# A change to a kernel

A Trainium2 kernel in raw Bass. Each change is traced through the code before it is run; then its result is given, and at the end why.

## The inputs

From the reference program:

~~~python
kernel_name = 'mk_seq_preln_d1_jaxref_r4_5ad24f'
_drawn_inputs = setup_inputs
def setup_inputs(seed: int=0):
    np.random.seed(seed)
    _w = jnp.asarray
    def _L0_attn_setup():
        import jax, jax.numpy as jnp
        import numpy as np
        EMB = 256
        HEADS = 16
        key = jax.random.key(seed)
        ks = jax.random.split(key, 6)
        s = 1.0 / np.sqrt(EMB)
        x = jax.random.normal(ks[0], (2, 512, EMB), dtype=jnp.float32)
        Wk = jax.random.normal(ks[1], (EMB, EMB), dtype=jnp.float32) * s
        Wq = jax.random.normal(ks[2], (EMB, EMB), dtype=jnp.float32) * s
        Wv = jax.random.normal(ks[3], (EMB, EMB), dtype=jnp.float32) * s
        Wo = jax.random.normal(ks[4], (EMB, EMB), dtype=jnp.float32) * s
        bo = jax.random.normal(ks[5], (EMB,), dtype=jnp.float32) * s
        return {'x': x, 'Wk': Wk, 'Wq': Wq, 'Wv': Wv, 'Wo': Wo, 'bo': bo}
    _L0_attn_in = _L0_attn_setup()
    def _L0_ffn_setup():
        import jax, jax.numpy as jnp
        import numpy as np
        B, T, D = (4, 512, 256)
        H, DH, E, SEL = (8, 64, 5, 2)
        def _topk_mask(logits, k):
            _, idx = jax.lax.top_k(logits, k)
            return jnp.sum(jax.nn.one_hot(idx, logits.shape[-1], dtype=logits.dtype), axis=-2)
        key = jax.random.key(seed)
        ks = jax.random.split(key, 7)
        s = 0.02
        x = jax.random.normal(ks[0], (B, T, D), dtype=jnp.float32)
        Wq = jax.random.normal(ks[1], (D, H * DH), dtype=jnp.float32) * s
        Wk = jax.random.normal(ks[2], (D, H * DH), dtype=jnp.float32) * s
        Ws = jax.random.normal(ks[3], (D, H * E), dtype=jnp.float32) * s
        Wd = jax.random.normal(ks[4], (D, H * E), dtype=jnp.float32) * s
        Wv = jax.random.normal(ks[5], (E, D, DH), dtype=jnp.float32) * s
        Wo = jax.random.normal(ks[6], (E, DH, D), dtype=jnp.float32) * s
        return {'x': x, 'Wq': Wq, 'Wk': Wk, 'Ws': Ws, 'Wd': Wd, 'Wv': Wv, 'Wo': Wo}
    _L0_ffn_in = _L0_ffn_setup()
    _d = {'L0_attn_x': _L0_attn_in['x'], 'L0_attn_Wk': _L0_attn_in['Wk'], 'L0_attn_Wq': _L0_attn_in['Wq'], 'L0_attn_Wv': _L0_attn_in['Wv'], 'L0_attn_Wo': _L0_attn_in['Wo'], 'L0_attn_bo': _L0_attn_in['bo'], 'L0_ffn_Wq': _L0_ffn_in['Wq'], 'L0_ffn_Wk': _L0_ffn_in['Wk'], 'L0_ffn_Ws': _L0_ffn_in['Ws'], 'L0_ffn_Wd': _L0_ffn_in['Wd'], 'L0_ffn_Wv': _L0_ffn_in['Wv'], 'L0_ffn_Wo': _L0_ffn_in['Wo']}
    _x0 = _d['L0_attn_x']
    _d['L0_attn_x'] = jax.random.normal(jax.random.fold_in(jax.random.key(seed), 1), (32, 512, 256), dtype=_x0.dtype)
    del _x0
    return _d
def setup_inputs(seed=0):
    import zlib
    import numpy as np
    out = dict(_drawn_inputs(seed))
    spreads = {}
    factors = {'L0_attn_Wk': 2.908,
     'L0_attn_Wq': 2.859,
     'L0_ffn_Wq': 8.0,
     'L0_ffn_Wk': 8.0,
     'L0_ffn_Ws': 6.204,
     'L0_ffn_Wd': 5.668,
     'L0_ffn_Wv': 2.857,
     'L0_ffn_Wo': 2.765}
    for name, (base, spread) in spreads.items():
        noise = np.random.default_rng([zlib.crc32(name.encode()), seed]).standard_normal(out[name].shape)
        drawn = base * np.exp(spread * noise) if base else spread * noise
        out[name] = jnp.asarray(drawn.astype(out[name].dtype))
    for name, factor in factors.items():
        out[name] = (out[name] * factor).astype(out[name].dtype)
    return out
~~~

## The kernel

This version passes the check below. Parts that the changes do not touch are left out, as marked.

~~~python
from contextlib import ExitStack
import numpy as np
import concourse.bass as bass
from concourse import mybir
NB, T, D = 32, 512, 256
F32, BF, F32R = mybir.dt.float32, mybir.dt.bfloat16, mybir.dt.float32r
ALU, ACT, AX = mybir.AluOpType, mybir.ActivationFunctionType, mybir.AxisListType
A_FROM, E_FROM, V_FROM = 0, 6, 7
F_FROM, X_FROM, U_FROM = 30, 35, 36
MIX, MIX_MORE = (33, 37, 40, 43), (34, 38, 42, 43)
PERIOD, FIRST, BEYOND = 16, -20, 64
SPLIT = -4
PLACE = {
# ... lines 14 to 21 left out
    "tu": [(54, 1), (54, 1), (54, 2)],
# ... lines 23 to 45 left out
        self.e, self.seen = e, {}
    def wait_ge(self, sem, value):
        if value > self.seen.get(sem, 0):
            self.e.wait_ge(sem, value)
            self.seen[sem] = value
class Count(dict):
    def __missing__(self, key):
        return 0
    def up(self, key):
        self[key] += 1
        return self[key]
def program(nc, t):
    nb = t["nb"]
    ctx = ExitStack()
    with ctx:
# ... lines 61 to 89 left out
        ks = sb("ks", [128, 8, 512], F32R)
        v32 = sb("v32", [128, 2, 4, 16, 17])
        mxa = sb("mxa", [128, 2, 16])
        mrow = sb("mrow", [16, 128], F32R)
        pa = sb("pa", [128, 3, 1024])
        t1 = sb("t1", [128, 512])
        rca = sb("rca", [128, 16])
        comb = sb("comb", [128, 512])
        ont = sb("ont", [128, 2, 512])
        xf = sb("xf", [128, 2, 2, 512], F32R)
        xg = sb("xg", [128, 4, 400])
        base = sb("base", [128, 64, 5])
        cmp = sb("cmp", [128, 4, 64, 4], BF)
        rank = sb("rank", [128, 64, 5])
        mask = sb("mask", [128, 2, 4, 2, 8, 5])
        sg = sb("sg", [128, 4, 8, 5])
        wvx = sb("wvx", [128, 4, 8, 5])
        vh = sb("vh", [128, 4, 4, 64])
        ff = sb("ff", [128, 3, 2, 512])
        fh = sb("fh", [128, 2, 2, 512], F32R)
        mxf = sb("mxf", [128, 2, 8])
# ... lines 111 to 117 left out
        w2 = sb("w2", [128, 4, 2, 5])
        pu = sb("pu", [128, 640])
        uu = sb("uu", [128, 4, 320])
        ut = sb("ut", [128, 3, 512])
        ots = sb("ots", [128, 4, 128])
        pmax = ctx.enter_context(nc.psum_tensor("pmax", [128, 1024], F32))
        pexp = ctx.enter_context(nc.psum_tensor("pexp", [128, 1024], F32))
        oa = ctx.enter_context(nc.psum_tensor("oa", [128, 512], F32))
        of = ctx.enter_context(nc.psum_tensor("of", [128, 512], F32))
        bank = [ctx.enter_context(nc.psum_tensor(f"bank{i}", [128, 512], F32)) for i in range(2)]
        parts = dram("parts", [2, 2, 2, 2, 128, 512], F32)
        rows_a = dram("rows_a", [2, 16, 128], F32)
        rows_f = dram("rows_f", [2, 8, 128], F32)
        m = {n: sem(n) for n in (
# ... lines 132 to 138 stand in the diff
            return d // PERIOD if d % PERIOD == 0 and 0 <= d < PERIOD * nb else None
        def within(q, first, n):
            for k in range(n):
                if (b := at(q, first + k)) is not None:
                    return b, k
            return None, 0
        def due(q, s, name, i):
            r, slot = PLACE[name][i]
            return at(q, r) if slot == s else None
        def spot(name, i):
            r, slot = PLACE[name][i]
            return r + slot // 2
        def rows(b):
            return xa[:, b % 3, :, :]
        triples = range(FIRST, PERIOD * (nb - 1) + BEYOND)
        def sync_program(e):
# ... lines 155 to 165 left out
            def store(b):
                w.wait_ge(m["resf"], 4 * (b + 1))
                if b:
                    w.wait_ge(m["out"], 16 * b)
                e.dma_start(t["out"][b].rearrange("(c p) n -> p c n", p=128), rows(b)).then_inc(m["out"], 16)
            def parts_out(b, k4):
                k = 4 * b + k4
                c, z = divmod(k4, 2)
                w.wait_ge(m["lo"], k + 1)
                if k:
                    w.wait_ge(m["pw"], 16 * k)
                if b >= 2:
                    w.wait_ge(m[f"pi{c}"], 128 * (b - 1))
                e.dma_start(parts[b % 2, c, z].rearrange("s p n -> p s n"),
# ... lines 180 to 186 stand in the diff
                dst = (qs, ks)[z]
                for g in range(2):
                    both, high = ((0, 32), (16, 0))[z]
                    e.dma_start(dst[64 * g + both:64 * g + both + 32, 4 * c:4 * c + 4, :].bitcast(F32),
                                src[g]).then_inc(m[f"pi{c}"], 16)
                    e.dma_start(dst[64 * g + high:64 * g + high + 16, 4 * c:4 * c + 4, :].bitcast(F32),
                                src[g, 0:16]).then_inc(m[f"pi{c}"], 16)
            def maxima_out(b, j):
                k = 4 * b + j
                w.wait_ge(m["ml"], k + 1)
                if k:
                    w.wait_ge(m["mw"], 16 * k)
                if k >= 2:
# ... lines 200 to 220 left out
            def expert_maxima_in(b, p):
                pair = 4 * b + p
                w.wait_ge(m["fw"], 16 * (pair + 1))
                w.wait_ge(m["init"], 1)
# ... lines 225 to 231 left out
            for q in triples:
# ... lines 233 to 238 left out
                        ("wv", wv[:, :, :], t["wv"].rearrange("(c p) n -> p c n", p=128)),
                        ("wo", wo[:, :, :], t["wo"].rearrange("(c p) n -> p c n", p=128)),
                        ("bo", bo[:, :], t["bo"]),
                        ("fq", ff[:, 0, :, :], t["fq"].rearrange("(c p) n -> p c n", p=128)),
                        ("fk", ff[:, 1, :, :], t["fk"].rearrange("(c p) n -> p c n", p=128)),
                        ("fg", ff[:, 2, :, 0:400], t["fg"].rearrange("(c p) n -> p c n", p=128)),
                        ("fo", fo[:, 0:2, :], t["fo"][0:256, :].rearrange("(c p) n -> p c n", p=128)),
                        ("fo", fo[0:64, 2, :], t["fo"][256:320, :]),
                    ]:
                        e.dma_start(dst, src).then_inc(m["w_" + name], 16)
                for j in range(4):
                    if (b := at(q, spot("mx", j))) is not None:
                        maxima_out(b, j)
# ... lines 252 to 258 stand in the diff
                    parts_in(b, 1, 0)
                    parts_in(b, 1, 1)
                for j in range(4):
                    if (b := at(q, spot("mx", j))) is not None:
                        maxima_in(b, j)
                for p in range(4):
                    if (b := at(q, spot("fmx", p))) is not None:
                        expert_maxima_in(b, p)
# ... lines 267 to 272 stand in the diff
                    load_again(b)
                if q > FIRST and (b := at(q, -20)) is not None:
                    load(b)
            for name in m:
                if name.startswith("w_"):
                    w.wait_ge(m[name], 32 if name == "w_fo" else 16)
            w.wait_ge(m["x"], 16 * nb)
            for i in range(3):
                if i < nb:
                    w.wait_ge(m[f"xr{i}"], 16 * len(range(i, nb, 3)))
            w.wait_ge(m["pw"], 16 * 4 * nb)
            w.wait_ge(m["pi0"], 128 * nb)
            w.wait_ge(m["pi1"], 128 * nb)
            w.wait_ge(m["mw"], 16 * 4 * nb)
            w.wait_ge(m["mr"], 32 * 4 * nb)
            w.wait_ge(m["fw"], 16 * 4 * nb)
            w.wait_ge(m["fr"], 32 * 4 * nb)
            w.wait_ge(m["out"], 16 * nb)
        def tensor_program(e):
# ... lines 292 to 305 left out
            def project(b, k4):
                c, z = divmod(k4, 2)
                w.wait_ge(m["w_wk" if z else "w_wq"], 16)
                w.wait_ge(m["xt"], 2 * (b + 1))
                bk = take(BANK["pj", k4], ("lo", 4 * b + k4 + 1))
# ... lines 311 to 314 left out
            def scores_max(b, i, qc):
                w.wait_ge(m[f"pi{i // 4}"], 128 * (b + 1))
                ps = take("max", ("mxa", 32 * b + 4 * i + qc + 1))
                for g in range(2):
                    r = e.matmul(ps[:, 512 * g:512 * g + 512], qs[64 * g:64 * g + 48, i, 128 * qc:128 * qc + 128],
                                 ks[64 * g:64 * g + 48, i, :], start=True, stop=True)
                r.then_inc(m["am"], 1)
            def transpose_max(b, j):
                w.wait_ge(m["mxa"], 32 * b + 8 * j + 8)
                bk = take(BANK["mx", j], ("ml", 4 * b + j + 1))
                e.transpose(bk[0:16, 0:128], mxa[:, (4 * b + j) % 2, :], ident[:, :]).then_inc(m["mt"], 1)
            def values(b, i2):
                w.wait_ge(m["w_wv"], 16)
                w.wait_ge(m["xt"], 2 * (b + 1))
                bk = take(BANK["v", i2], ("vev", 2 * b + i2 + 1))
                for i in range(2):
                    for f in range(2):
                        tc = 2 * i2 + i
                        r = e.matmul(bk[:, 256 * i:256 * i + 256], xt[:, f, 128 * tc:128 * tc + 128], wv[:, f, :],
                                     start=(f == 0), stop=(f == 1))
# ... lines 335 to 341 stand in the diff
                    r = e.matmul(ps[:, 512 * g:512 * g + 512], ks[64 * g:64 * g + 49, i, 128 * kc:128 * kc + 128],
                                 qs[64 * g:64 * g + 49, i, :], start=True, stop=True)
                r.then_inc(m["ae"], 1)
            def attend(b, j, kc):
# ... lines 346 to 352 stand in the diff
                for h in range(4):
                    r = e.matmul(oa[32 * h:32 * h + 17, :], v32[:, b % 2, kc, 4 * j + h, :],
                                 pa[:, (step + h // 2) % 3, 512 * (h % 2):512 * (h % 2) + 512],
                                 start=(kc == 0), stop=(kc == 3))
                r.then_inc(m["apv"], 1)
            def out_project(b, i2):
                w.wait_ge(m["w_wo"], 16)
                w.wait_ge(m["ont"], 2 * (b + 1))
                bk = take(BANK["wo", i2], ("resa", 2 * b + i2 + 1))
                for i in range(2):
                    for f in range(2):
                        tc = 2 * i2 + i
                        r = e.matmul(bk[:, 256 * i:256 * i + 256], ont[:, f, 128 * tc:128 * tc + 128], wo[:, f, :],
                                     start=(f == 0), stop=(f == 1))
                r.then_inc(m["wo"], 1)
            def transpose_n(b, f):
                w.wait_ge(m["nf"], b + 1)
                bk = take(BANK["tn", f], ("xfl", 2 * b + f + 1))
# ... lines 371 to 373 left out
            def gates(b, i):
                w.wait_ge(m["wlo"], 3)
                w.wait_ge(m["xfl"], 2 * (b + 1))
                bk = take(BANK["gates", i], ("cmp", 4 * b + i + 1))
# ... lines 378 to 382 left out
            def front(b, k8):
                p, z = divmod(k8, 2)
                w.wait_ge(m["wlo"], 3)
                w.wait_ge(m["xfl"], 2 * (b + 1))
# ... lines 387 to 392 left out
            def expert_max(b, p, qc):
                pair, B = 4 * b + p, p % 2
                w.wait_ge(m["fhi"], 2 * pair + 2)
                ps = take("max", ("mxf", 4 * pair + qc + 1))
# ... lines 397 to 400 left out
            def transpose_expert_max(b, p):
                pair = 4 * b + p
                w.wait_ge(m["mxf"], 4 * pair + 4)
                bk = take(BANK["fmx", p], ("mfr", pair + 1))
                e.transpose(bk[0:8, 0:128], mxf[:, pair % 2, :], ident[:, :]).then_inc(m["ft"], 1)
            def expert_exp(b, p, kc):
                pair = 4 * b + p
                w.wait_ge(m["ff"], 2 * pair + 2)
                w.wait_ge(m["init"], 1)
                w.wait_ge(m["fr"], 32 * (pair + 1))
                ps = take("exp", ("exf", 4 * pair + kc + 1))
                for u in range(2):
                    e.matmul(ps[:, 512 * u:512 * u + 512], ff[64 * u:64 * u + 64, pair % 3, 1, 128 * kc:128 * kc + 128],
                             ff[64 * u:64 * u + 64, pair % 3, 0, :], start=True, stop=False)
                for u in range(2):
                    r = e.matmul(ps[:, 512 * u:512 * u + 512], sel[64 * u:64 * u + 64, :],
                                 shift[64 * u:64 * u + 64, pair % 2, :], start=False, stop=True)
                r.then_inc(m["fe"], 1)
            def expert_attend(b, p, kc):
# ... lines 420 to 426 stand in the diff
                    for c in range(2):
                        r = e.matmul(of[64 * u + 32 * c:64 * u + 32 * c + 32, :],
                                     vh[:, kc, 2 * (p % 2) + u, 32 * c:32 * c + 32],
                                     pf[:, step % 3, 512 * u:512 * u + 512], start=(kc == 0), stop=(kc == 3))
                r.then_inc(m["fpv"], 1)
            def expert_sums(b, p):
                pair = 4 * b + p
                w.wait_ge(m["sum"], 4 * (pair + 1))
                w.wait_ge(m["exf"], 4 * pair + 4)
                w.wait_ge(m["init"], 1)
                bk = take(BANK["sums", p], ("ssb", pair + 1))
                for a in range(2):
                    for u in range(2):
# ... lines 440 to 444 left out
            def transpose_outputs(b, p):
                pair = 4 * b + p
                w.wait_ge(m["osb"], pair + 1)
                bk = take(BANK["tro", p], ("ots", pair + 1))
                for i in range(4):
                    r = e.transpose(bk[:, 128 * i:128 * i + 128], osb[:, 128 * i:128 * i + 128], ident[:, :])
                r.then_inc(m["tro"], 1)
            def transpose_sums(b, p):
                pair = 4 * b + p
                w.wait_ge(m["ssb"], pair + 1)
                bk = take(BANK["trs", p], ("w2", pair + 1))
                for i in range(4):
                    r = e.transpose(bk[:, 128 * i:128 * i + 128], ssb[:, 128 * i:128 * i + 128], ident[:, :])
# ... lines 458 to 465 stand in the diff
                r.then_inc(m["tu"], 1)
            def expert_out(b, tc):
                w.wait_ge(m["w_fo"], 32)
                w.wait_ge(m["ut"], 3 * (b + 1))
                bk = take(BANK["fo", tc], ("resf", 4 * b + tc + 1))
                for k3, mm in enumerate((128, 128, 64)):
                    r = e.matmul(bk[:, 0:256], ut[0:mm, k3, 128 * tc:128 * tc + 128],
                                 fo[0:mm, k3, :], start=(k3 == 0), stop=(k3 == 2))
                r.then_inc(m["fo"], 1)
            def other(q, s):
                for j in range(4):
                    if (b := due(q, s, "mx", j)) is not None:
                        transpose_max(b, j)
# ... lines 479 to 487 left out
                for k4 in range(4):
                    if (b := due(q, s, "pj", k4)) is not None:
                        project(b, k4)
# ... lines 491 to 502 left out
                for k3 in range(3):
                    if (b := due(q, s, "tu", k3)) is not None:
# ... lines 505 to 545 left out
        def scalar_program(e):
# ... lines 547 to 550 left out
                    w.wait_ge(m["av"], 2 * b)
                    w.wait_ge(m["pj"], 4 * b)
                e.copy(xt[:, f, :], bank[BANK["tx", f]][:, :]).then_inc(m["xt"], 1)
            def high_part(b, k4):
                k = 4 * b + k4
                w.wait_ge(m["pj"], k + 1)
                if k:
                    w.wait_ge(m["pw"], 16 * k)
                e.copy(pt[:, 0, :], bank[BANK["pj", k4]][:, :]).then_inc(m["hi"], 1)
            def copy_max(b, j):
                k = 4 * b + j
                w.wait_ge(m["mt"], k + 1)
                if k:
                    w.wait_ge(m["mw"], 16 * k)
# ... lines 565 to 571 stand in the diff
                       bank[BANK["v", i2]][:, :].rearrange("p (i h d) -> p i h d", i=2, h=16)
                       ).then_inc(m["vev"], 1)
            def exponential(b, j, kc, y):
                step = 32 * b + 8 * j + 2 * kc + y
                w.wait_ge(m["ae"], step + 1)
                if step >= 3:
                    w.wait_ge(m["apv"], (step - 3) // 2 + 1)
                e.activation(pa[:, step % 3, :], pexp[:, :], ACT.Exp, scale=0.0625).then_inc(m["exa"], 1)
            def normal(x, out, k):
                for i in range(4):
                    r = e.activation(out[:, i, :], x[:, i, :], ACT.Identity, bias=nm[:, k, i:i + 1],
                                     scale=rs[:, k, i:i + 1])
                return r
            def copy_xf(b, f):
# ... lines 586 to 590 left out
            def copy_gates(b, i):
                w.wait_ge(m["fg"], 4 * b + i + 1)
                if b:
                    w.wait_ge(m["fv"], 36 * b)
                    w.wait_ge(m["mask"], b)
                e.copy(xg[:, i, :], bank[BANK["gates", i]][:, 0:400]).then_inc(m["xg"], 1)
            def sigmoid_exp(b):
                w.wait_ge(m["xg"], 4 * b + 4)
                if b:
                    w.wait_ge(m["wvx"], b)
                e.activation(sg[:, :, :, :].rearrange("p i h e -> p i (h e)"), xg[:, :, 320:360], ACT.Exp,
# ... lines 602 to 618 left out
            def expert_exponential(b, p, kc):
                step = 4 * (4 * b + p) + kc
                w.wait_ge(m["fe"], step + 1)
                if step >= 3:
                    old = step - 3
                    w.wait_ge(m["fpv"], old + 1)
# ... lines 625 to 628 left out
                e.activation(pf[:, step % 3, :], pexp[:, :], ACT.Exp, scale=0.125).then_inc(m["exf"], 1)
            def copy_out(b, p):
                pair = 4 * b + p
                w.wait_ge(m["fpv"], 4 * pair + 4)
                if pair:
                    w.wait_ge(m["tro"], pair)
                e.copy(osb[:, :], of[:, :]).then_inc(m["osb"], 1)
            def copy_sums(b, p):
                pair = 4 * b + p
                w.wait_ge(m["sm"], pair + 1)
                if pair:
                    w.wait_ge(m["trs"], pair)
                e.copy(ssb[:, :], bank[BANK["sums", p]][:, :]).then_inc(m["ssb"], 1)
# ... lines 642 to 648 stand in the diff
            def copy_u(b, k3):
                mm = (128, 128, 64)[k3]
                w.wait_ge(m["tu"], 3 * b + k3 + 1)
                if b:
                    w.wait_ge(m["fo"], 4 * b)
                e.copy(ut[0:mm, k3, :], bank[BANK["tu", k3]][0:mm, :]).then_inc(m["ut"], 1)
            def other(q, s):
                for j in range(4):
                    if (b := due(q, s, "mx", j)) is not None:
                        copy_max(b, j)
                for k8 in range(8):
                    if (b := due(q, s, "front", k8)) is not None:
                        expert_high(b, k8)
# ... lines 662 to 667 left out
                for k4 in range(4):
                    if (b := due(q, s, "pj", k4)) is not None:
                        high_part(b, k4)
# ... lines 671 to 678 left out
                for k3 in range(3):
                    if (b := due(q, s, "tu", k3)) is not None:
# ... lines 681 to 690 left out
            def weights():
                for i, (name, to, n) in enumerate((("w_fq", fq, 512), ("w_fk", fk, 512), ("w_fg", fg, 400))):
                    w.wait_ge(m[name], 16)
                    e.copy(to[:, 0, :, :], ff[:, i, :, 0:n]).then_inc(m["whi"], 1)
            for q in triples:
# ... lines 696 to 700 left out
                if (b := at(q, 26)) is not None:
                    w.wait_ge(m["nmf"], b + 1)
                    w.wait_ge(m["tpx"], 2 * min(b + 3, nb))
                    normal(rows(b), xn, 1).then_inc(m["nf"], 1)
                if (b := at(q, -16)) is not None:
                    w.wait_ge(m["nma"], b + 1)
                    normal(xn, xn, 0).then_inc(m["na"], 1)
                for p in range(4):
                    if (b := at(q, 39 + 4 * p)) is not None:
# ... lines 710 to 714 left out
                other(q, 1)
                b, k = within(q, X_FROM, 16)
                if b is not None:
                    expert_exponential(b, k // 4, k % 4)
                other(q, 2)
        def vector_program(e):
            w, n = Waits(e), Count()
            def step(instruction):
                instruction.then_inc(m["v"], 1)
                return n.up("v")
            def initial():
                e.memset(oa[:, :], 0.0)
                e.memset(ones[:, :], 1.0)
# ... lines 728 to 735 stand in the diff
                e.memset(sel[64:65, :].bitcast(F32), 1.0).then_inc(m["init"], 1)
            def statistics(x, k, some):
                made = [step(e.bn_stats(st[:, k, i, :], x[:, i, :])) for i in some]
                for i, value in zip(some, made):
                    w.wait_ge(m["v"], value)
                    n["mv", k] = step(e.bn_aggr(mv[:, k, i, :], st[:, k, i, :]))
            def variance(k):
                w.wait_ge(m["v"], n["mv", k])
                return e.tensor_scalar_add(ve[:, k, :], mv[:, k, :, 1], 1e-5)
            def shift_rows(k):
                return e.scalar_tensor_tensor(nm[:, k, :], mv[:, k, :, 0], -1.0, rs[:, k, :], ALU.mult, ALU.mult)
            def low_part(b, k4):
                k = 4 * b + k4
                w.wait_ge(m["hi"], k + 1)
                e.tensor_tensor(pt[:, 1, :], bank[BANK["pj", k4]][:, :], pt[:, 0, :].bitcast(F32),
                                ALU.subtract).then_inc(m["lo"], 1)
            def row_max(b, i, qc):
# ... lines 753 to 756 left out
                to = mxa[:, k % 2, :].rearrange("p (g n) -> p g n", g=2)
                place = 4 * (i % 2) + qc
                e.tensor_reduce(to[:, :, place:place + 1], pmax[:, :].rearrange("p (g n) -> p g n", g=2), AX.X, ALU.max,
                                negate=True).then_inc(m["mxa"], 1)
            def gather(b, j):
                a = j % 2
                w.wait_ge(m["apv"], 16 * b + 4 * j + 4)
                if 4 * b + j:
                    w.wait_ge(m["comb"], 4 * b + j)
                e.transpose(t1[:, :], oa[:, :]).then_inc(m["ta"], 1)
                w.wait_ge(m["ta"], 4 * b + j + 1)
# ... lines 768 to 770 left out
                if a == 0 and 4 * b + j:
                    w.wait_ge(m["ont"], 2 * b + j // 2)
                e.tensor_tensor(comb[:, :].rearrange("p (k j) -> p k j", j=32)[:, :, 16 * a:16 * a + 16], t4[:, :, 0:16],
                                rca[:, :].unsqueeze(2).to_broadcast([128, 16, 16]), ALU.mult).then_inc(m["comb"], 1)
            def turn(b, j):
                w.wait_ge(m["comb"], 4 * b + j + 1)
                if b:
                    w.wait_ge(m["wo"], 2 * b)
                e.transpose(ont[:, j // 2, :], comb[:, :]).then_inc(m["ont"], 1)
            def residual_first(b, i2):
# ... lines 781 to 783 left out
                e.tensor_tensor(x[:, 2 * i2:2 * i2 + 2, :],
                                bank[BANK["wo", i2]][:, :].rearrange("p (i n) -> p i n", i=2),
                                x[:, 2 * i2:2 * i2 + 2, :], ALU.add).then_inc(m["resa"], 1)
            def compare(b, i):
                gl, to = (x.rearrange("p (g e) -> p g e", e=5)
                          for x in (bank[BANK["gates", i]][:, 320:400], xg[:, i, 320:400]))
                w.wait_ge(m["xg"], 4 * b + i + 1)
                if b:
                    w.wait_ge(m["ranked"], 9 * b)
                for d in range(1, 5):
                    r = e.tensor_tensor(cmp[:, d - 1, 16 * i:16 * i + 16, 0:5 - d], gl[:, :, d:5], to[:, :, 0:5 - d],
                                        ALU.is_gt)
                r.then_inc(m["cmp"], 1)
            def masks(b):
                w.wait_ge(m["ranked"], 9 * b + 9)
                if b >= 2:
                    w.wait_ge(m["w2"], 4 * (b - 1))
                e.tensor_scalar(mask[:, b % 2, :, :, :, :].rearrange("p i z h e -> p (i z h e)"),
                                rank[:, :, :].rearrange("p g e -> p (g e)"), 1.5, None,
                                ALU.is_lt).then_inc(m["mask"], 1)
            def sigmoid(b):
# ... lines 805 to 807 left out
                e.reciprocal(sg[:, :, :, :], sg[:, :, :, :]).then_inc(m["sgr"], 1)
            def weights():
                for i, (to, n) in enumerate(((fq, 512), (fk, 512), (fg, 400))):
                    w.wait_ge(m["whi"], i + 1)
                    e.tensor_tensor(to[:, 1, :, :], ff[:, i, :, 0:n], to[:, 0, :, :].bitcast(F32),
                                    ALU.subtract).then_inc(m["wlo"], 1)
            def low_xf(b, f):
                w.wait_ge(m["xf"], 2 * b + f + 1)
                e.tensor_tensor(xf[:, 1, f, :], bank[BANK["tn", f]][:, :], xf[:, 0, f, :].bitcast(F32),
                                ALU.subtract).then_inc(m["xfl"], 1)
            def expert_row_max(b, p, qc):
                pair = 4 * b + p
                w.wait_ge(m["fm"], 4 * pair + qc + 1)
                if pair >= 2:
                    w.wait_ge(m["ft"], pair - 1)
                to = mxf[:, pair % 2, :].rearrange("p (u n) -> p u n", u=2)
                e.tensor_reduce(to[:, :, qc:qc + 1], pmax[:, :].rearrange("p (u n) -> p u n", u=2), AX.X, ALU.max,
                                negate=True).then_inc(m["mxf"], 1)
            def expert_weights(b, p):
                pair = 4 * b + p
                bk = bank[BANK["trs", p]][:, :].rearrange("p (i a u z) -> p i u a z", i=4, a=2, u=2)
                w.wait_ge(m["trs"], pair + 1)
                k = step(e.tensor_reduce(rcf[:, :, :], bk[:, :, :, :, 0], AX.X, ALU.add))
                w.wait_ge(m["v"], k)
# ... lines 832 to 841 stand in the diff
                e.tensor_tensor(x[:, tc, :], bank[BANK["fo", tc]][:, 0:256], x[:, tc, :], ALU.add).then_inc(m["resf"], 1)
            def other(q, s):
                for f in range(2):
                    if (b := due(q, s, "tn", f)) is not None:
                        low_xf(b, f)
                for k4 in range(4):
                    if (b := due(q, s, "pj", k4)) is not None:
                        low_part(b, k4)
                for i2 in range(2):
                    if (b := due(q, s, "wo", i2)) is not None:
                        residual_first(b, i2)
                for tc in range(4):
                    if (b := due(q, s, "fo", tc)) is not None:
# ... lines 855 to 862 left out
            for q in triples:
# ... lines 864 to 869 left out
                for j in (1, 3):
                    if (b := at(q, V_FROM + 4 + 4 * j)) is not None:
                        turn(b, j)
                if (b := at(q, 24)) is not None:
                    w.wait_ge(m["resa"], 2 * b + 2)
                    if b:
                        w.wait_ge(m["nmf"], b)
# ... lines 877 to 885 left out
                for j in range(4):
                    if (b := at(q, V_FROM + 3 + 4 * j)) is not None:
                        gather(b, j)
                if (b := at(q, 24)) is not None:
                    statistics(rows(b), 1, (2, 3))
                    if b:
                        w.wait_ge(m["rsf"], b)
                    variance(1).then_inc(m["vef"], 1)
                if (b := at(q, 25)) is not None:
                    w.wait_ge(m["rsf"], b + 1)
                    if b:
                        w.wait_ge(m["nf"], b)
                    shift_rows(1).then_inc(m["nmf"], 1)
                if (b := at(q, 32)) is not None:
# ... lines 900 to 905 stand in the diff
                        w.wait_ge(m["nma"], b)
                    statistics(xn, 0, (0, 1, 2, 3))
                    if b:
                        w.wait_ge(m["rsa"], b)
                    variance(0).then_inc(m["vea"], 1)
                if (b := at(q, -17)) is not None:
                    w.wait_ge(m["rsa"], b + 1)
                    if b:
                        w.wait_ge(m["na"], b)
                    shift_rows(0).then_inc(m["nma"], 1)
        def gpsimd_program(e):
            w, n = Waits(e), Count()
            def add_bias(b):
# ... lines 919 to 921 left out
                for i in range(4):
                    e.tensor_tensor(x[:, i, :], x[:, i, :], bo[:, :], ALU.add).then_inc(m["xb"], 1)
            def ranks(b):
                w.wait_ge(m["init"], 1)
                if b:
                    w.wait_ge(m["mask"], b)
                e.tensor_copy(rank[:, :, :], base[:, :, :]).then_inc(m["ranked"], 1)
                w.wait_ge(m["cmp"], 4 * b + 4)
                for d in range(1, 5):
                    w.wait_ge(m["ranked"], 9 * b + 2 * d - 1)
                    e.tensor_tensor(rank[:, :, 0:5 - d], rank[:, :, 0:5 - d], cmp[:, d - 1, :, 0:5 - d],
                                    ALU.add).then_inc(m["ranked"], 1)
                    w.wait_ge(m["ranked"], 9 * b + 2 * d)
                    e.tensor_tensor(rank[:, :, d:5], rank[:, :, d:5], cmp[:, d - 1, :, 0:5 - d],
                                    ALU.subtract).then_inc(m["ranked"], 1)
            def weights_in(b):
                w.wait_ge(m["mask"], b + 1)
                w.wait_ge(m["sgr"], b + 1)
                if b:
                    w.wait_ge(m["fv"], 36 * b)
                e.tensor_tensor(wvx[:, :, :, :], sg[:, :, :, :], mask[:, b % 2, :, 0, :, :],
                                ALU.mult).then_inc(m["wvx"], 1)
            def mix_values(b, p, some):
                pair = 4 * b + p
                to = vh[:, :, 2 * (p % 2):2 * (p % 2) + 2, :]
                prod = pu[:, 0:512].rearrange("p (i u k) -> p i u k", i=4, u=2)
                w.wait_ge(m["wvx"], b + 1)
                w.wait_ge(m["xg"], 4 * b + 4)
                if pair >= 2:
                    w.wait_ge(m["fpv"], 4 * (pair - 1))
                for x in some:
                    if n["ua"]:
                        w.wait_ge(m["ua"], n["ua"])
                    if x == 1 and pair:
                        w.wait_ge(m["fv"], 9 * pair)
                    if x > 1:
                        w.wait_ge(m["fv"], 9 * pair + 2 * x - 1)
                    e.tensor_tensor(
                        prod if x else to,
                        xg[:, :, 64 * x:64 * x + 64].unsqueeze(2).to_broadcast([128, 4, 2, 64]),
                        wvx[:, :, 2 * p:2 * p + 2, x:x + 1].to_broadcast([128, 4, 2, 64]),
                        ALU.mult).then_inc(m["fv"], 1)
                    if x:
                        w.wait_ge(m["fv"], 9 * pair + 2 * x)
                        e.tensor_tensor(to, to, prod, ALU.add).then_inc(m["fv"], 1)
                        n["fv"] = 9 * pair + 2 * x + 1
            def add_sums(b, p, kc):
# ... lines 969 to 971 left out
                for u in range(2):
# ... lines 973 to 980 left out
                    e.tensor_tensor(acc[:, u, :], was, pf[:, (first + kc) % 3, cut], ALU.add).then_inc(m["sum"], 1)
            def mix_outputs(b, p, u):
                pair = 4 * b + p
                h = 2 * p + u
                w.wait_ge(m["ots"], pair + 1)
                w.wait_ge(m["w2"], pair + 1)
                if h == 0 and b:
                    w.wait_ge(m["tu"], 3 * b)
                if n["fv"]:
                    w.wait_ge(m["fv"], n["fv"])
                for i2 in range(2):
                    cut = slice(2 * i2, 2 * i2 + 2)
                    if n["ua"]:
                        w.wait_ge(m["ua"], n["ua"])
                    to = pu[:, :].rearrange("p (i n) -> p i n", i=2) if h else uu[:, cut, :]
                    e.tensor_tensor(
                        to.rearrange("p i (e k) -> p i e k", k=64),
                        ots[:, cut, 64 * u:64 * u + 64].unsqueeze(2).to_broadcast([128, 2, 5, 64]),
                        w2[:, cut, u, :].unsqueeze(3).to_broadcast([128, 2, 5, 64]), ALU.mult).then_inc(m["um"], 1)
                    if h:
                        w.wait_ge(m["um"], 4 * pair + 2 * u + i2 + 1)
                        e.tensor_tensor(uu[:, cut, :], uu[:, cut, :], to, ALU.add).then_inc(m["ua"], 1)
# ... lines 1003 to 1009 stand in the diff
                    if b:
                        w.wait_ge(m["nf"], b)
                    e.tensor_tensor(rs[:, 1, :], ve[:, 1, :], nhalf[:, :], ALU.pow).then_inc(m["rsf"], 1)
                if (b := at(q, -17)) is not None:
                    w.wait_ge(m["vea"], b + 1)
                    if b:
                        w.wait_ge(m["na"], b)
                    e.tensor_tensor(rs[:, 0, :], ve[:, 0, :], nhalf[:, :], ALU.pow).then_inc(m["rsa"], 1)
                if (b := at(q, 32)) is not None:
                    ranks(b)
                for p in range(4):
                    if (b := at(q, 37 + 4 * p)) is not None:
                        add_sums(b, p, 1)
# ... lines 1023 to 1038 stand in the diff
        block = ctx.enter_context(nc.Block())
        block.sync(sync_program)
        block.tensor(tensor_program)
        block.scalar(scalar_program)
        block.vector(vector_program)
        block.gpsimd(gpsimd_program)
def kernel(L0_attn_x, L0_attn_Wk, L0_attn_Wq, L0_attn_Wv, L0_attn_Wo, L0_attn_bo, L0_ffn_Wq, L0_ffn_Wk, L0_ffn_Ws,
           L0_ffn_Wd, L0_ffn_Wv, L0_ffn_Wo):
    import concourse.bacc as bacc
    from concourse.bass_utils import run_bass_kernel_spmd
    def qk(w):
        return np.asarray(w).T.reshape(256, 2, 8, 16).transpose(0, 1, 3, 2).reshape(256, 256)
    arrays = {
        "x": np.asarray(L0_attn_x),
# ... lines 1053 to 1065 left out
    nb = arrays["x"].shape[0]
# ... lines 1067 to 1069 left out
    t["out"] = nc.dram_tensor("out_y", (nb, T, D), mybir.dt.float32, kind="ExternalOutput").ap()
    t["nb"] = nb
# ... lines 1072 to 1074 left out
~~~

## The check

Each version is built for the chip and then run in the instruction-level simulator with its race detector on. The run must end, and the outputs must be finite and agree with the reference within bounds. A version can fail by a data race, a semaphore race, a deadlock, NaN or inf, wrong values, a read of memory that it has not written, or a refusal by the build. The simulator fills memory that was never written with NaN and refuses most reads of bytes that still belong to an earlier tile. The race detector takes semaphore waits and drains, with what follows from them, as order. Queue order serves between TensorE's matmuls and transposes, except in the row-tile case below; on another engine it does not order a compute instruction's write after an earlier compute instruction's read, whatever the distance. It also counts as data races, when nothing orders them, two engines on one PSUM bank and 32-partition quadrant, reads included; two matmuls from different row tiles of one tiling mode into one bank and quadrant; and two Pool instructions in which different Q7 cores both read or both write the same 16 partitions, the cores being counted from each operand's start partition. A wait on an engine's compute instruction covers its earlier compute instructions. Most reads of SBUF or PSUM bytes last written under another tensor's name are refused, padding included.

## Change 1, to the kernel above

~~~diff
--- before.py
+++ after.py
@@ -132,7 +132,7 @@
             "w_ident w_wq w_wk w_wv w_wo w_bo w_fq w_fk w_fg w_fo x xr0 xr1 xr2 out pw pi0 pi1 mw mr fw fr "
             "tpx tpn pj am mt av ae apv wo fg fj fm ft fe fpv sm tro trs tu fo "
             "whi xt hi ml vev exa na nf xf xg sgx fhi ff mfr exf osb ssb ots ut "
-            "wlo xfl v vea nma vef nmf lo mxa ta comb ont resa mask cmp sgr mxf w2 resf init "
+            "wlo xfl v vea nma vef nmf lo mxa ta comb ont resa mask cmp sgr lv lu mxf w2 resf init "
             "ginit rsa rsf xb fv sum um ua ranked wvx").split()}
         def at(q, r):
             d = q - r
@@ -180,7 +180,7 @@
                             pt[:, :, :].bitcast(F32)).then_inc(m["pw"], 16)
             def parts_in(b, c, z):
                 w.wait_ge(m["pw"], 16 * (4 * b + 2 * c + z + 1))
-                w.wait_ge(m["init"], 1)
+                w.wait_ge(m["ginit"], 3)
                 if b:
                     w.wait_ge(m["ae"], 32 * (b - 1) + 16 * c + 16)
                 src = parts[b % 2, c, z].rearrange("s (d i g) n -> g (s d) i n", i=4, g=2)
@@ -252,7 +252,7 @@
                 for p in range(4):
                     if (b := at(q, spot("fmx", p))) is not None:
                         expert_maxima_out(b, p)
-                if (b := at(q, -2)) is not None:
+                if (b := at(q, -2)) is not None and b:
                     parts_in(b, 0, 0)
                     parts_in(b, 0, 1)
                 if (b := at(q, 6)) is not None:
@@ -267,6 +267,8 @@
                 for k4 in range(4):
                     if (b := at(q, spot("pj", k4))) is not None:
                         parts_out(b, k4)
+                        if b == 0 and k4 < 2:
+                            parts_in(0, 0, k4)
                 if (b := at(q, 63)) is not None:
                     store(b)
                 if (b := at(q, 16)) is not None:
@@ -335,7 +337,7 @@
                 r.then_inc(m["av"], 1)
             def scores_exp(b, j, kc, y):
                 i = 2 * j + y
-                w.wait_ge(m["init"], 1)
+                w.wait_ge(m["ginit"], 3)
                 w.wait_ge(m["mr"], 32 * (4 * b + j + 1))
                 ps = take("exp", ("exa", 32 * b + 8 * j + 2 * kc + y + 1))
                 for g in range(2):
@@ -346,7 +348,7 @@
                 step = 32 * b + 8 * j + 2 * kc
                 w.wait_ge(m["exa"], step + 2)
                 w.wait_ge(m["vev"], 2 * b + kc // 2 + 1)
-                w.wait_ge(m["ginit"], 1)
+                w.wait_ge(m["ginit"], 3)
                 w.wait_ge(m["init"], 1)
                 if kc == 0 and 4 * b + j:
                     w.wait_ge(m["ta"], 4 * b + j)
@@ -420,7 +422,10 @@
                 pair = 4 * b + p
                 step = 4 * pair + kc
                 w.wait_ge(m["exf"], step + 1)
-                w.wait_ge(m["fv"], 9 * (pair + 1))
+                if b == nb - 1:
+                    w.wait_ge(m["lv"], 9 * (p + 1))
+                else:
+                    w.wait_ge(m["fv"], 9 * (pair + 1))
                 if kc == 0 and pair:
                     w.wait_ge(m["osb"], pair)
                 for u in range(2):
@@ -458,8 +463,11 @@
                 r.then_inc(m["trs"], 1)
             def transpose_u(b, k3):
                 mm = (128, 128, 64)[k3]
-                w.wait_ge(m["ua"], 14 * (b + 1))
-                w.wait_ge(m["um"], 16 * (b + 1))
+                if b == nb - 1:
+                    w.wait_ge(m["lu"], 15)
+                else:
+                    w.wait_ge(m["ua"], 14 * (b + 1))
+                    w.wait_ge(m["um"], 16 * (b + 1))
                 bk = take(BANK["tu", k3], ("ut", 3 * b + k3 + 1))
                 for i in range(4):
                     r = e.transpose(bk[0:mm, 128 * i:128 * i + 128], uu[:, i, 128 * k3:128 * k3 + mm], ident[:, :])
@@ -565,7 +573,7 @@
                 e.copy(mrow[:, :], bank[BANK["mx", j]][0:16, 0:128]).then_inc(m["ml"], 1)
             def copy_v(b, i2):
                 w.wait_ge(m["av"], 2 * b + i2 + 1)
-                w.wait_ge(m["ginit"], 1)
+                w.wait_ge(m["ginit"], 3)
                 if b >= 2:
                     w.wait_ge(m["apv"], 16 * (b - 2) + 14 + 2 * i2)
                 e.copy(v32[:, b % 2, 2 * i2:2 * i2 + 2, :, 0:16],
@@ -642,7 +650,9 @@
             def copy_tokens(b, p):
                 pair = 4 * b + p
                 w.wait_ge(m["tro"], pair + 1)
-                if pair:
+                if b == nb - 1 and p:
+                    w.wait_ge(m["lu"], 4 * p - 1)
+                elif pair:
                     w.wait_ge(m["um"], 4 * pair)
                 e.copy(ots[:, :, :], bank[BANK["tro", p]][:, :].rearrange("p (i d) -> p i d", d=128)
                        ).then_inc(m["ots"], 1)
@@ -728,8 +738,6 @@
                 e.memset(shift[:, :, :].bitcast(F32), 0.0)
                 for i in range(5):
                     e.memset(base[:, :, i:i + 1], float(i))
-                for g in range(2):
-                    e.memset(ks[64 * g + 32:64 * g + 64, :, :].bitcast(F32), 1.0)
                 k = step(e.memset(sel[:, :].bitcast(F32), 0.0))
                 w.wait_ge(m["v"], k)
                 e.memset(sel[0:1, :].bitcast(F32), 1.0)
@@ -832,10 +840,63 @@
                 k = step(e.reciprocal(rcf[:, :, :], rcf[:, :, :]))
                 w.wait_ge(m["v"], k)
                 w.wait_ge(m["mask"], b + 1)
-                if pair:
+                if b == nb - 1 and p:
+                    w.wait_ge(m["lu"], 4 * p - 1)
+                elif pair:
                     w.wait_ge(m["um"], 4 * pair)
                 e.tensor_tensor(w2[:, :, :, :], mask[:, b % 2, :, 1, 2 * p:2 * p + 2, :],
                                 rcf[:, :, :].unsqueeze(3).to_broadcast([128, 4, 2, 5]), ALU.mult).then_inc(m["w2"], 1)
+            def last_values(p, some):
+                b = nb - 1
+                pair = 4 * b + p
+                to = vh[:, :, 2 * (p % 2):2 * (p % 2) + 2, :]
+                prod = pa[:, 0, 0:512].rearrange("p (i u k) -> p i u k", i=4, u=2)
+                w.wait_ge(m["wvx"], b + 1)
+                w.wait_ge(m["xg"], 4 * b + 4)
+                w.wait_ge(m["apv"], 16 * nb)
+                if pair >= 2:
+                    w.wait_ge(m["fpv"], 4 * (pair - 1))
+                if b:
+                    w.wait_ge(m["fv"], 36 * b)
+                for x in some:
+                    if x == 1 and p:
+                        w.wait_ge(m["lv"], 9 * p)
+                    if x > 1:
+                        w.wait_ge(m["lv"], 9 * p + 2 * x - 1)
+                    if x and n["lu"]:
+                        w.wait_ge(m["lu"], n["lu"])
+                    e.tensor_tensor(
+                        prod if x else to,
+                        xg[:, :, 64 * x:64 * x + 64].unsqueeze(2).to_broadcast([128, 4, 2, 64]),
+                        wvx[:, :, 2 * p:2 * p + 2, x:x + 1].to_broadcast([128, 4, 2, 64]),
+                        ALU.mult).then_inc(m["lv"], 1)
+                    n.up("lv")
+                    if x:
+                        w.wait_ge(m["lv"], 9 * p + 2 * x)
+                        e.tensor_tensor(to, to, prod, ALU.add).then_inc(m["lv"], 1)
+                        n.up("lv")
+            def last_outputs(p, u):
+                b = nb - 1
+                h = 2 * p + u
+                w.wait_ge(m["ots"], 4 * b + p + 1)
+                w.wait_ge(m["w2"], 4 * b + p + 1)
+                w.wait_ge(m["lv"], n["lv"])
+                if h == 0 and b:
+                    w.wait_ge(m["tu"], 3 * b)
+                    w.wait_ge(m["ua"], 14 * b)
+                    w.wait_ge(m["um"], 16 * b)
+                to = pa[:, 1:3, :].rearrange("p x n -> p (x n)")[:, 0:1280].rearrange("p (i n) -> p i n", i=4)
+                to = to if h else uu[:, :, :]
+                if h:
+                    w.wait_ge(m["lu"], 2 * h - 1)
+                e.tensor_tensor(
+                    to.rearrange("p i (e k) -> p i e k", k=64),
+                    ots[:, :, 64 * u:64 * u + 64].unsqueeze(2).to_broadcast([128, 4, 5, 64]),
+                    w2[:, :, u, :].unsqueeze(3).to_broadcast([128, 4, 5, 64]), ALU.mult).then_inc(m["lu"], 1)
+                if h:
+                    w.wait_ge(m["lu"], 2 * h)
+                    e.tensor_tensor(uu[:, :, :], uu[:, :, :], to, ALU.add).then_inc(m["lu"], 1)
+                n["lu"] = 2 * h + 1
             def residual_second(b, tc):
                 x = rows(b)
                 w.wait_ge(m["fo"], 4 * b + tc + 1)
@@ -900,6 +961,15 @@
                     sigmoid(b)
                 if (b := at(q, 33)) is not None:
                     masks(b)
+                for p in range(4):
+                    if at(q, MIX[p]) == nb - 1:
+                        last_values(p, (0, 1))
+                    if at(q, MIX_MORE[p]) == nb - 1:
+                        last_values(p, (2, 3, 4))
+                    if at(q, 40 + 4 * p) == nb - 1:
+                        last_outputs(p, 0)
+                    if at(q, 41 + 4 * p) == nb - 1:
+                        last_outputs(p, 1)
                 if (b := at(q, -18)) is not None:
                     w.wait_ge(m["x"], 16 * (b + 1))
                     if b:
@@ -1003,7 +1073,9 @@
                         n.up("ua")
             e.memset(nhalf[:, :], -0.5)
             e.memset(v32[:, :, :, :, 16:17], 1.0).then_inc(m["ginit"], 1)
-            w.wait_ge(m["ginit"], 1)
+            for g in range(2):
+                e.memset(ks[64 * g + 32:64 * g + 64, :, :].bitcast(F32), 1.0).then_inc(m["ginit"], 1)
+            w.wait_ge(m["ginit"], 3)
             for q in triples:
                 if (b := at(q, 25)) is not None:
                     w.wait_ge(m["vef"], b + 1)
@@ -1023,16 +1095,16 @@
                     if (b := at(q, 38 + 4 * p)) is not None:
                         add_sums(b, p, 2)
                 for p in range(4):
-                    if (b := at(q, 40 + 4 * p)) is not None:
+                    if (b := at(q, 40 + 4 * p)) is not None and b < nb - 1:
                         mix_outputs(b, p, 0)
-                    if (b := at(q, 41 + 4 * p)) is not None:
+                    if (b := at(q, 41 + 4 * p)) is not None and b < nb - 1:
                         mix_outputs(b, p, 1)
                 if (b := at(q, 33)) is not None:
                     weights_in(b)
                 for p in range(4):
-                    if (b := at(q, MIX[p])) is not None:
+                    if (b := at(q, MIX[p])) is not None and b < nb - 1:
                         mix_values(b, p, (0, 1))
-                    if (b := at(q, MIX_MORE[p])) is not None:
+                    if (b := at(q, MIX_MORE[p])) is not None and b < nb - 1:
                         mix_values(b, p, (2, 3, 4))
                 if (b := at(q, 18)) is not None:
                     add_bias(b)
~~~

### Trace

1. Hunks in order.
- Semaphores `lv`, `lu` added.
- `parts_in`, `scores_exp`: wait `init` 1 becomes `ginit` 3.
- `parts_in(0, 0, z)` moves from q = -2 to directly after `parts_out(0, k4)`, k4 < 2; touches `parts`, `qs`, `ks`, `pw`, `pi0`.
- `attend`, `copy_v`: `ginit` 1 becomes 3.
- `expert_attend`, `transpose_u`, `copy_tokens`, `expert_weights`: for b = 31 they wait on `lv`/`lu` instead of `fv`/`ua`/`um`, the last two only for p > 0.
- The `ks` memsets leave VectorE `initial` and go to GpSimd, each incrementing `ginit`.
- New VectorE `last_values`, `last_outputs`: write `vh`, `uu`, scratch in `pa`; read `xg`, `wvx`, `ots`, `w2`.
- GpSimd skips `mix_values` and `mix_outputs` for b = 31.

2. Counts of `lv`. Each p gives 1 for x = 0 and 2 for x = 1..4, so 9; `lv` = 9(p+1) after p, which is what `expert_attend` waits for. For p = 0: the x=0 product makes 1, the x=1 product 2, the add waits `9p + 2x` = 2, makes 3; x=2 waits `9p + 2x - 1` = 3. For p = 3: x=1 waits 27, the last add waits 35, makes 36. With MIX = (33, 37, 40, 43) and MIX_MORE = (34, 38, 42, 43) the calls come in order of p, and at r = 43 `(0, 1)` precedes `(2, 3, 4)`. Counts agree.

3. Counts of `lu`. h = 0 makes 1; each later h makes 2, so 2h+1 after h and 15 after h = 7, matching `transpose_u`. `copy_tokens` and `expert_weights` wait `4 * p - 1`: for p = 1 that is 3, reached after h = 1; for p = 3, 11, after h = 5. The last readers of `ots` and `w2` are covered. For p = 0, b = 31 the `elif` waits `um` 4·124 = 496 = 16·31, which GpSimd still delivers.

4. Scratch in `pa`. Is ScalarE or TensorE still on `pa`? `last_values` waits `apv` 16·32 = 512, the last `attend`, which itself waited `exa` for the last `exponential`. `last_outputs` follows in the VectorE stream behind that wait. Attention of b = 31 ends at V_FROM + 15 = 22, before r = 33, so 512 is reachable. `prod` is slot 0, 512 columns; `to` is slots 1 and 2, 1280 of 2048 columns, split 4 × 320 = 4 × 5 × 64. Disjoint, in bounds, written under `pa` before being read. `to` is rewritten at h only after `lu` ≥ 2h−1, the previous add.

5. `vh` and `uu`. The x = 0 write to `vh` waits `fpv` 4(pair−1): for pair 124 that is 492, the end of pair 122, which used the same half; `fv` 36·31 = 1116 covers GpSimd's last writes. For p = 2 the `fpv` wait of 500 follows from `lv` 9, so VectorE's own earlier adds are covered too. `uu` at h = 0 waits `tu` 93, `ua` 434, `um` 496, all of batch 30. Operands are fp32 SBUF from partition 0, three free dims; legal on VectorE.

6. Cycles for b = 31. On VectorE, `masks` at r = 33 precedes `last_values(0, (0, 1))`, which waits `wvx` 32; GpSimd `weights_in` at r = 33 needs `mask`, `sgr` (r = 32) and `fv` 1116, whose calls lie at r = 43 of batch 30, that is r = 27. No cycle. `last_values(2)` at r = 40 waits `fpv` 500, the end of pair 124; `expert_attend` starts at U_FROM = 36, so ends at 39. `last_values(3)` at 43 waits the end of pair 125, also r = 43, after the row maxima of that triple if the printed order holds; GpSimd had the same wait there. `last_outputs(0, 0)` at r = 40 waits `w2`, made by VectorE's own `expert_weights`; its place in PLACE is left out, but `other(q, s)` is not printed among the lines after the new block, and GpSimd consumed `w2` at the same r. `last_outputs(0, 0)` is issued before `last_values(2, …)` at r = 40 and TensorE needs `lv` 27 only from r = 44. `transpose_u` at 54 follows h = 7 at r = 53. No cycle shows in the printed lines.

7. Moved `parts_in(0, 0, k4)`. It waits `pw` 16(k4+1), given by the `parts_out` just issued, and `ginit` 3. `pi0` still gains 4 × 16 per call, 128 for b = 0. Batch 1's call waits `ae` 16, which follows `pi0` 128, so increments of two batches do not mix. The next `parts_out` already waited `pw` 16k. The DMAs write `ks` partitions 64g + 0..47; the memsets write 64g + 32..63; `ginit` 3 orders them. Partition 64g+48 read by `scores_exp` is covered by its `ginit` 3 wait. The dropped `init` wait: `qs` writes by `initial` are not in the printed lines.

8. `ginit`. All three increments come from GpSimd; every printed waiter asks for 3, which only the third increment meets. Other waiters, if any, are left out.

9. Neighbours of the new Pool memsets. The stream is now: `memset(nhalf)`, `memset(v32[..., 16:17])`, `memset(ks[32:64])`, `memset(ks[96:128])`, with no wait until `w.wait_ge(m["ginit"], 3)` after all four. The Trainium skill, GPSIMD Engine Reference, states that consecutive Pool instructions are no barrier between Q7 cores. The check counts two Pool instructions in which different cores write the same 16 partitions, with cores counted from each operand's start partition.
- `nhalf` and `v32` start at partition 0 (`v32` spans 128): core 2 writes 32..47, core 3 writes 48..63, core 6 writes 96..111, core 7 writes 112..127.
- `ks[32:64]` starts at 32: core 0 writes 32..47, core 1 writes 48..63.
- `ks[96:128]` starts at 96: core 0 writes 96..111, core 1 writes 112..127.
Do the two `ks` memsets clash? Different partitions; no. Does the `v32` memset clash with `ks[32:64]`? Partitions 32..47 are written by core 2 in one and core 0 in the other. The rule is stated over partitions, not bytes, so different tensors do not exempt it. Is there an order? The `v32` memset increments `ginit` to 1, but the line `w.wait_ge(m["ginit"], 1)` that followed it is removed, and the replacement stands after the `ks` memsets. Nothing orders the pair; this is a counted data race in the opening instructions. Later Pool instructions are behind the wait for 3 and are safe.

10. Build. A GpSimd memset on SBUF of an fp32 view, 32 partitions from 32 and 96, 4096 elements per partition, is a listed GpSimd operation; the Trainium skill does not say that such a start is refused. Two more semaphores are taken; no SBUF is added.

11. Weighing. The last-batch path closes on counts, scratch ordering and printed cycles, with one place resting on PLACE entries left out, and it is reached only at the end. The unordered Pool pair of step 9, `v32` memset against `ks[32:64]` memset, is issued at the start on every schedule and comes first. The forecast is a data race.

Verdict before the run: it fails with a data race (chance of passing: 24 in 100).

### Result

The version failed with a data race.

~~~text
RaceCondition: Serialization hazard (Pool instruction with Q7 core 2 writing SBUF partitions 32-47 then Pool instruction with Q7 core 0 writing SBUF partitions 32-47): the earlier instruction is Pool instruction #6 and engine Pool is only synchronized with Pool instructions through #4 when the current instruction issues; two Q7 cores both reading, or both writing, the same 16 SBUF partitions at the same time can corrupt data and hang the Pool engine (seen on trn2 hardware). Make the Pool engine wait for the earlier instruction's completion before it issues the current one.
Earlier instruction:
I-42846 :  PL Memset out=[dt.float32@s_v32_set+16:[[2176, 128], [17, 128]]] mode=Const constant=1065353216  update:S[m_ginit]++1
Current instruction:
I-42847 :  PL Memset out=[dt.float32@s_ks_set+131072:[[4096, 32], [1, 4096]]] mode=Const constant=1065353216  update:S[m_ginit]++1
~~~

## Trying a fix

Step 9 found this. Instruction #6, I-42846, is the `v32` memset, core 2; I-42847 is `ks[32:64]`, core 0; both write partitions 32-47, and Pool is synchronized only through #4. A wait for `ginit` 1 must stand between them.

~~~diff
--- before.py
+++ after.py
@@ -1074,4 +1074,5 @@
             e.memset(nhalf[:, :], -0.5)
             e.memset(v32[:, :, :, :, 16:17], 1.0).then_inc(m["ginit"], 1)
+            w.wait_ge(m["ginit"], 1)
             for g in range(2):
                 e.memset(ks[64 * g + 32:64 * g + 64, :, :].bitcast(F32), 1.0).then_inc(m["ginit"], 1)
~~~

The wait covers both full-height memsets before either `ks` memset. Those two write 32-63 and 96-127, so they do not clash, and `ginit` still reaches 3. The wait depends only on Pool's own earlier instruction. The remaining risk lies in the last batch: `last_outputs` now blocks VectorE on `ots` and `w2`, and the places of their producers are left out. A pass is likelier than a hidden deadlock. Chance of passing: 76 in 100.

The patched version passed the check.

The run confirms that the wait closes the race and that no deadlock shows in the last batch; the patched version was not run on a chip. The patch cures the fault and keeps the whole move, giving up only the overlap of the `ks` memsets with the one before. That overlap had to go for `ks[96:128]` too, since core 6 against core 0 writes 96-111. The declaration of `nhalf` is left out; its height follows from its use beside `rs` and `ve`, and the reported pair does not need it.

## Why change 1 failed

The deciding rule comes from the check and its message: two Q7 cores must not both write the same 16 partitions unordered, whatever the tensor. Before the change, `w.wait_ge(m["ginit"], 1)` stood directly behind the `v32` memset, and the `ks` memsets ran on VectorE, so the Q7 rule did not reach them. The message reports corruption and Pool hangs seen on trn2.

The trace in hindsight. Step 9 decided it, and its pair is the one in the message. Step 6 rested on PLACE entries and a VectorE order that are left out, step 8 on unprinted `ginit` waiters. Step 7's doubt about `qs` closes by reading: `initial` is printed in full and does not write `qs`. The patched version differs by one wait, so in the simulator the other doubts close too: no deadlock for b = 31, no race from the dropped `init` wait, no refusal by the build, as step 10 expected. The trace named no second fault.

To carry over. When an instruction is moved or added onto GpSimd, count the Q7 cores of each operand from its start partition and compare them with those of the Pool instructions that are not ordered against it, whatever the tensor. Where different cores both read or both write the same 16 partitions, the two instructions need an order, such as a semaphore wait between them; a wait after the group comes too late.
